# A change to a kernel

A Trainium2 kernel in raw Bass. Each change is traced through the code before it is run; then its result is given, and at the end why.

## The inputs

From the reference program:

~~~python
kernel_name = 'mk_macaron_d1_jaxref_r8_69a2a2'
_drawn_inputs = setup_inputs
def setup_inputs(seed: int=0):
    np.random.seed(seed)
    _w = jnp.asarray
    def _L0_attn_setup():
        import jax, jax.numpy as jnp
        import numpy as np
        COSINE_SIM_SCALE = 8.0
        LN_EPS = 1e-05
        HEADS = 8
        def _l2norm(t, eps=1e-12):
            return t * jax.lax.rsqrt(jnp.sum(t * t, axis=-1, keepdims=True) + eps)
        key = jax.random.key(seed)
        k1, k2, k3 = jax.random.split(key, 3)
        b, n, dim = (2, 256, 128)
        inner = 64
        return {'x': jax.random.normal(k1, (b, n, dim), dtype=jnp.float32), 'ln_w': jnp.ones((dim,), dtype=jnp.float32), 'ln_b': jnp.zeros((dim,), dtype=jnp.float32), 'w_qkv': jax.random.normal(k2, (dim, 3 * inner), dtype=jnp.float32) * 0.02, 'w_out': jax.random.normal(k3, (inner, dim), dtype=jnp.float32) * 0.02}
    _L0_attn_in = _L0_attn_setup()
    def _L0_ffn_setup():
        import jax, jax.numpy as jnp
        import numpy as np
        TEMPERATURE = 0.5
        CAPACITY_FACTOR = 1.25
        TOP_K = 1
        key = jax.random.key(seed)
        ks = jax.random.split(key, 5)
        B, S, D, H, E = (4, 256, 128, 256, 8)
        s = 0.02
        return {'x': jax.random.normal(ks[0], (B, S, D), jnp.float32), 'gate_w': jax.random.normal(ks[1], (E, D), jnp.float32) * s, 'gate_b': jnp.zeros((E,), jnp.float32), 'rms_w': jnp.ones((E,), jnp.float32), 'w1': jax.random.normal(ks[2], (E, D, H), jnp.float32) * s, 'b1': jnp.zeros((E, H), jnp.float32), 'w2': jax.random.normal(ks[3], (E, H, D), jnp.float32) * s, 'b2': jnp.zeros((E, D), jnp.float32)}
    _L0_ffn_in = _L0_ffn_setup()
    _d = {'L0_attn_x': _L0_attn_in['x'], 'L0_attn_ln_w': _L0_attn_in['ln_w'], 'L0_attn_ln_b': _L0_attn_in['ln_b'], 'L0_attn_w_qkv': _L0_attn_in['w_qkv'], 'L0_attn_w_out': _L0_attn_in['w_out'], 'L0_ffn_gate_w': _L0_ffn_in['gate_w'], 'L0_ffn_gate_b': _L0_ffn_in['gate_b'], 'L0_ffn_rms_w': _L0_ffn_in['rms_w'], 'L0_ffn_w1': _L0_ffn_in['w1'], 'L0_ffn_b1': _L0_ffn_in['b1'], 'L0_ffn_w2': _L0_ffn_in['w2'], 'L0_ffn_b2': _L0_ffn_in['b2']}
    _x0 = _d['L0_attn_x']
    _d['L0_attn_x'] = jax.random.normal(jax.random.fold_in(jax.random.key(seed), 1), (2, 1024, 128), dtype=_x0.dtype)
    del _x0
    return _d
def setup_inputs(seed=0):
    import zlib
    import numpy as np
    out = dict(_drawn_inputs(seed))
    spreads = {'L0_attn_ln_w': (1.0, 0.6),
     'L0_attn_ln_b': (0.0, 0.8),
     'L0_ffn_gate_b': (0.0, 0.8),
     'L0_ffn_rms_w': (1.0, 0.6),
     'L0_ffn_b1': (0.0, 0.1),
     'L0_ffn_b2': (0.0, 0.1)}
    factors = {'L0_attn_w_qkv': 4.813, 'L0_attn_w_out': 4.617, 'L0_ffn_gate_w': 8.0}
    for name, (base, spread) in spreads.items():
        noise = np.random.default_rng([zlib.crc32(name.encode()), seed]).standard_normal(out[name].shape)
        drawn = base * np.exp(spread * noise) if base else spread * noise
        out[name] = jnp.asarray(drawn.astype(out[name].dtype))
    for name, factor in factors.items():
        out[name] = (out[name] * factor).astype(out[name].dtype)
    return out
~~~

## The kernel

This version passes the check below. Parts that the changes do not touch are left out, as marked.

~~~python
from contextlib import ExitStack
import concourse.bass as bass
import numpy as np
from concourse import mybir
from concourse.alu_op_type import AluOpType as ALU
P = 128
BATCH, SEQ, DIM = 2, 1024, 128
TOKENS = BATCH * SEQ
TILES = TOKENS // P
GROUP_TILES = 4
GROUP = GROUP_TILES * P
GROUPS = TOKENS // GROUP
EXPERTS, HIDDEN = 8, 256
CHUNKS = EXPERTS * HIDDEN // P
# ... lines 15 to 18 left out
RING = 4
VECTOR_ROUNDS = ((1, 2, 5, 7, 11, 13, 15), (1, 3, 6, 7, 12, 13, 15))
HEADS, HEAD_DIM = 8, 8
INNER = HEADS * HEAD_DIM
QUADS = 2
ROW = 32
SPREAD = ROW // QUADS
BLOCKS = GROUP // ROW
SCALE = 8.0
LN_EPS = 1e-5
L2_EPS = 1e-12
RMS_EPS = float(np.finfo(np.float32).eps)
S_SETS = 3
P_SLOTS = 8
# ... lines 33 to 38 stand in the diff
          gate_product=3, gate_logits=4, gate_shift=9, gate_tanh=11, gate_weight=12, att_stats=(3, 4),
          att_aggregate=6, att_normalise=(9, 11), att_transpose=14, att_copy=13, att_qkv=15, qk_squares=0,
          qk_copy=1, qk_sums=0, qk_guesses=1, qk_high=10, qk_transpose=12, q_copy=12, k_copy=12)
AT_ZERO = dict(AT, ln_stats=(1, 2), ln_aggregate=3, ln_normalise=(5, 6), ln_low=11, gate_logits=6)
AT_THIRD = dict(AT, qk_transpose=13, q_copy=13, k_copy=13, ln_normalise=(2, 3), ln_transpose=5, ln_copy=5, ln_low=7,
# ... lines 44 to 48 left out
BANK_H, BANK_Y, BANK_LN, BANK_YT, BANK_GATE = 0, 4, 5, 5, 7
BANK_YT_LAST = 6
BANK_QT, BANK_KT = 6, 7
# ... lines 52 to 60 left out
def build(nc, x, ln_w, ln_b, w_qkv, w_out, gate_w, gate_b, rms_w, w1, b1, w2, b2, out):
    f32, f32r, f16 = mybir.dt.float32, mybir.dt.float32r, mybir.dt.float16
# ... lines 63 to 68 left out
    with ctx:
        def sb(name, shape, dt=f32):
            return ctx.enter_context(nc.sbuf_tensor(name, shape, dt))
        def sem(name):
            return ctx.enter_context(nc.semaphore(name))
# ... lines 74 to 119 left out
        qk_raw = sb("qk_raw", [P, GROUP_TILES, 2 * INNER])
        qkn = sb("qkn", [P, 2, GROUP_TILES * HEADS, HEAD_DIM])
        q_stack = sb("q_stack", [P, GROUP_TILES * HEADS, ROW], f16)
        k_stack = sb("k_stack", [P, GROUP_TILES * HEADS, ROW], f16)
        qT = sb("qT", [P, QUADS, TOKENS], f16)
        kT = sb("kT", [P, QUADS, TOKENS], f16)
# ... lines 126 to 131 left out
        ps = ctx.enter_context(nc.psum_tensor("ps", [P, 8, GROUP], f32))
# ... lines 133 to 143 left out
        bn_done, mv_done, var_done, rstd_done, xn_done, ln_t, xf_done = (
# ... lines 145 to 147 left out
        gate_mm, gate_logits_done, gate_self, gate_rms_done, gate_shifted, gate_tanh_done, gate_ready = (
            sem(n) for n in ("gate_mm", "gate_logits_done", "gate_self", "gate_rms_done", "gate_shifted", "gate_tanh_done",
# ... lines 150 to 153 left out
        y_evac, y_t, resid = sem("y_evac"), sem("y_t"), sem("resid")
        qkv_mm, qkv_copied, sq_done, seed_done, newton_done, qkn_done, hi16_done, stack_done, stack_t, qT_done, kT_done = (
            sem(n) for n in ("qkv_mm", "qkv_copied", "sq_done", "seed_done", "newton_done", "qkn_done", "hi16_done",
# ... lines 157 to 161 left out
        job_filled, job_emptied = sem("job_filled"), sem("job_emptied")
        units = [(b, qg, quad) for b in range(BATCH) for qg in range(Q_GROUPS) for quad in range(QUADS)]
        steps = []
        for u, (b, qg, quad) in enumerate(units):
            items = score_items(qg)
            for k, item in enumerate(items):
                for pair in range(2):
                    steps.append(dict(unit=u, b=b, qg=qg, quad=quad, pair=pair, item=item, first=(k == 0),
                                      last=(k == len(items) - 1), local=k,
# ... lines 171 to 176 left out
        quads_until_unit = [max(i for i, st in enumerate(steps) if st["unit"] == u) // 2 + 1 for u in range(len(units))]
        last_quad = [n - 1 for n in quads_until_unit]
        halves = ((0, 1), (2, 3))
        SEED_OPS = 4
# ... lines 181 to 188 stand in the diff
                (quad_steps, "project", (pairs - 1, None))]
        assert len({at for at, *_ in jobs}) == len(jobs)
        job_number = {(kind, arg): n for n, (_, kind, arg) in enumerate(jobs)}
        def score_set(s):
# ... lines 193 to 200 left out
        def pair_of_job(n):
            return steps[2 * min(jobs[n][0], quad_steps - 1)]["unit"] // QUADS
        def v_part(quad):
            return slice(SPREAD * quad, SPREAD * quad + HEAD_DIM)
        def v_of(tiles, quad):
            return v_ones[:, tiles, 4 * quad:4 * quad + 4, v_part(quad)]
# ... lines 207 to 226 left out
        def v_columns(qkv, quad):
            at = 2 * INNER + INNER // QUADS * quad
            return qkv[:, :, at:at + INNER // QUADS].rearrange("p t (h d) -> p t h d", h=4)
        def zero_fill(eng, tiles, done):
            eng.memset(v_ones[:, tiles, 0:4, HEAD_DIM + 1:ROW], 0.0).then_inc(done, 1)
# ... lines 232 to 238 stand in the diff
            return 3 if p >= LAST - 1 else 4
        def newton_until(p):
            return 3 * sum(newton_steps(i) for i in range(p + 1))
        def inverse_lengths(eng, p, rounds=range(3)):
            eng.wait_ge(seed_done, SEED_OPS * p + SEED_OPS)
            for step in rounds:
                done = newton_until(p - 1) + newton_steps(p) * step
                if done:
                    eng.wait_ge(newton_done, done)
                eng.tensor_tensor(newton[:, :, :], rnorm[:, :, :], rnorm[:, :, :], ALU.mult).then_inc(newton_done, 1)
                eng.wait_ge(newton_done, done + 1)
                eng.tensor_tensor(newton[:, :, :], newton[:, :, :], ss[:, :, :], ALU.mult).then_inc(newton_done, 1)
                eng.wait_ge(newton_done, done + 2)
                if newton_steps(p) == 3:
                    eng.scalar_tensor_tensor(rnorm[:, :, :], newton[:, :, :], 1.5, rnorm[:, :, :], ALU.subtract,
                                             ALU.mult).then_inc(newton_done, 1)
                else:
                    eng.tensor_scalar(newton[:, :, :], newton[:, :, :], 1.0, -1.5, ALU.mult, ALU.add).then_inc(newton_done, 1)
                    eng.wait_ge(newton_done, done + 3)
                    eng.tensor_tensor(rnorm[:, :, :], rnorm[:, :, :], newton[:, :, :], ALU.mult).then_inc(newton_done, 1)
        def low_features(eng, g):
# ... lines 260 to 269 stand in the diff
            for which in range(2):
                eng.tensor_tensor(
                    qkn[:, which, :, :].rearrange("p (t h) d -> p t h d", t=GROUP_TILES),
                    qk_raw[:, :, INNER * which:INNER * which + INNER].rearrange("p t (h d) -> p t h d", h=HEADS),
                    rnorm[:, :, HEADS * which:HEADS * which + HEADS].unsqueeze(3)
                    .to_broadcast([P, GROUP_TILES, HEADS, HEAD_DIM]), ALU.mult).then_inc(qkn_done, 1)
# ... lines 276 to 280 left out
        def low_parts(eng, p):
            eng.wait_ge(hi16_done, 2 * p + 2)
# ... lines 283 to 287 left out
        def _(sp):
# ... lines 289 to 299 left out
            sp.dma_start(small[0:CHUNKS, :], b1.rearrange("e (c p) -> (e c) p", p=P)).then_inc(small_in, 16)
            sp.dma_start(small[CHUNKS:CHUNKS + 1, :], ln_w.unsqueeze(0)).then_inc(small_in, 16)
            sp.dma_start(small[CHUNKS + 1:CHUNKS + 2, :], ln_b.unsqueeze(0)).then_inc(small_in, 16)
            sp.dma_start(small[CHUNKS + 2:SMALL, :], gate_w).then_inc(small_in, 16)
# ... lines 304 to 320 left out
            for g in range(GROUPS):
                for tiles in (halves if g == LAST else (range(GROUP_TILES),)):
                    t0, t1 = 4 * g + tiles[0], 4 * g + tiles[-1] + 1
                    sp.wait_ge(resid, GROUP_TILES * GROUPS + t1)
                    sp.dma_start(out_d[:, t0:t1, :], x_sb[:, t0:t1, :]).then_inc(out_stored, 16)
            sp.wait_ge(out_stored, 16 * (GROUPS + 1))
        @block.tensor
        def _(pe):
            def ln_transpose(kind, n, others):
                pe.wait_ge(xn_done[kind], GROUP_TILES * n + GROUP_TILES)
                pe.wait_ge(xf_done[kind], n)
                pe.wait_ge(xf_done[1 - kind], others)
                for i in range(GROUP_TILES):
                    m = pe.transpose(ps[:, BANK_LN, P * i:P * i + P], xn[:, kind, i, :], ident[:, :])
                m.then_inc(ln_t[kind], 1)
            def first_transposes(half, done):
                for i in halves[half]:
                    pe.wait_ge(xn_done[FFN], i + 1)
                    m = pe.transpose(ps[:, FIRST_BANKS[half], P * i:P * i + P], xn[:, FFN, i, :], ident[:, :])
                m.then_inc(done, 1)
            def gate_product(F):
                pe.wait_ge(xf_done[FFN], F + 1)
                pe.wait_ge(gate_logits_done, F)
# ... lines 344 to 350 left out
            def up(layer, F, c, g):
# ... lines 352 to 354 left out
                bank = ps[:, BANK_H + c % RING, :]
# ... lines 356 to 371 left out
                pe.matmul(bank, w1_hi[:, w], xT_lo[:, cols_g], start=False, stop=True).then_inc(up_done, 1)
            def down(layer, F, c):
# ... lines 374 to 378 left out
                else:
                    pe.wait_ge(gelu_done, CHUNKS * F + c + 1)
                if starts:
                    pe.wait_ge(w2_hi_ready, c // 4 + 1)
                pe.matmul(y, w2_hi[:, w], h_hi[:, c % RING, :], start=(c == 0), stop=False)
                if starts:
                    pe.wait_ge(w2_ready, c // 4 + 1)
                pe.matmul(y, w2_lo[:, w], h_hi[:, c % RING, :], start=False, stop=False)
                pe.wait_ge(split_done, CHUNKS * F + c + 1)
                pe.matmul(y, w2_hi[:, w], h_lo[:, c % RING, :], start=False, stop=(c == CHUNKS - 1)).then_inc(down_done, 1)
            def y_transposes(F, bank=BANK_YT, ln_groups=GROUPS, att_groups=LAST):
                pe.wait_ge(y_evac, F + 1)
                if bank == BANK_LN:
                    pe.wait_ge(xf_done[FFN], ln_groups)
# ... lines 393 to 399 stand in the diff
            def ffn_group(layer, g):
                F = GROUPS * layer + g
                last = isinstance(g, int) and g == LAST
                first = isinstance(g, int) and g == 0
                operands = layer == 0
                at = schedule(layer, g)
                for c in range(CHUNKS):
                    if c:
                        down(layer, F, c)
                    if c + LAG < CHUNKS:
                        up(layer, F, c + LAG, g)
                    elif not last:
                        up(layer, F + 1, c + LAG - CHUNKS, g + 1)
                    if c == 0:
                        if layer or not first:
                            pe.wait_ge(y_evac, F)
                        down(layer, F, 0)
                        if not first:
                            y_transposes(F - 1, ln_groups=F + 1, att_groups=g - 1 if operands else LAST)
                    if layer == 1 and first and c == 3:
# ... lines 420 to 426 stand in the diff
                            pe.wait_ge(job_emptied, len(jobs))
                        gate_product(F)
                    if c == at["ln_transpose"] and not last:
# ... lines 430 to 440 stand in the diff
                        pe.wait_ge(gelu_done, CHUNKS * GROUPS - 2)
                        scores(0)
                    if operands and last and c >= at["att_qkv"]:
# ... lines 444 to 461 stand in the diff
                m.then_inc(qkv_mm, 1)
            def transpose_stack(stack, bank):
                dst = ps[:, bank, :].bitcast(f16)
                for quad in range(QUADS):
                    for i in range(GROUP_TILES):
                        src = stack[:, HEADS * i + 4 * quad:HEADS * i + 4 * quad + 4, :].rearrange("p h r -> p (h r)")
                        m = pe.transpose(dst[:, GROUP * quad + P * i:GROUP * quad + P * i + P], src, ident16[:, :])
                return m
            def stack_transposes(p):
                pe.wait_ge(stack_done, 2 * p + 2)
                pe.wait_ge(qkv_copied, p + 1)
                pe.wait_ge(gate_logits_done, p + 3)
                pe.wait_ge(qT_done, p)
                pe.wait_ge(kT_done, p)
                transpose_stack(q_stack, BANK_QT)
                transpose_stack(k_stack, BANK_KT).then_inc(stack_t, 1)
            def scores(s):
# ... lines 479 to 481 left out
                for kt, q0, width, at in st["item"]:
                    k0 = SEQ * st["b"] + P * kt
                    qc = SEQ * st["b"] + GROUP * st["qg"] + q0
                    for hd in range(2):
                        j = 2 * st["pair"] + hd
                        rows = slice(ROW * j, ROW * j + ROW)
                        m = pe.matmul(ps[:, 2 * score_set(s) + hd, at:at + width], kT[rows, st["quad"], k0:k0 + P],
                                      qT[rows, st["quad"], qc:qc + width], start=True, stop=True)
                m.then_inc(scores_done, 1)
            def pv(k):
                s = 2 * k
                st = steps[s]
                pair = st["unit"] // QUADS
# ... lines 495 to 504 stand in the diff
                else:
                    pe.wait_ge(exp_done, s + 2)
                for n, (kt, q0, width, at) in enumerate(st["item"]):
                    for j in range(4):
                        m = pe.matmul(ps[ROW * j:ROW * j + ROW, bank, q0:q0 + width],
                                      v_ones[:, SEQ // P * st["b"] + kt, 4 * st["quad"] + j, :],
                                      probs[:, (s + j // 2) % P_SLOTS, j % 2, at:at + width],
                                      start=(opens and n == 0), stop=(closes and n == len(st["item"]) - 1))
                m.then_inc(pv_done, 1)
            def fill(n):
                _, kind, arg = jobs[n]
# ... lines 516 to 521 stand in the diff
                if kind in ("q_stack", "k_stack"):
                    pe.wait_ge(stack_done, 2 * arg + 2)
# ... lines 524 to 534 stand in the diff
                    pair, half = arg
                    pe.wait_ge(o_ready, pair + 1)
                    for tile in tiles if half is None else [tiles[i] for i in halves[half]]:
                        m = pe.matmul(bank[:, tile], o_feat[:, tile], wout_sb[:, :], start=True, stop=True)
                m.then_inc(job_filled, 1)
# ... lines 540 to 548 left out
            pe.transpose(ps[:, BANK_GATE, 0:SMALL], small[:, :], ident[0:SMALL, 0:SMALL])
            first_transposes(1, ln_t[FFN])
            pe.wait_ge(b2_in, 16)
            pe.matmul(ps[:, BANK_GATE, COL_B2:COL_B2 + 1], b2_sb[:, :], ones[0:EXPERTS, 0:1],
                      start=True, stop=True).then_inc(small_t, 1)
            keep_busy(2)
# ... lines 555 to 561 stand in the diff
                if k < quad_steps:
# ... lines 563 to 577 stand in the diff
                    if k == 0:
                        y_transposes(LAST, BANK_YT_LAST)
                if k >= PV_LAG:
                    if k == quad_steps + PV_LAG - 1:
# ... lines 582 to 589 left out
            for half, bank in enumerate((BANK_YT, BANK_YT_LAST)):
                pe.wait_ge(y_evac, 2 * GROUPS + half)
                if half == 0:
                    pe.wait_ge(xf_done[FFN], 2 * GROUPS)
# ... lines 594 to 597 left out
        def _(act):
            def ffn_features(layer, F, g):
                act.wait_ge(ln_t[FFN], F + 1 - layer)
                act.wait_ge(xT_ready, F)
                act.wait_ge(gate_mm, F)
                nc.scalar.activation(xf[:, FFN, :], ps[:, BANK_LN, :], ACT.Copy).then_inc(xf_done[FFN], 1)
                act.wait_ge(xf_done[FFN], F + 1)
                nc.scalar.activation(xT_hi[:, ds(g * GROUP, GROUP)], xf[:, FFN, :], ACT.Copy).then_inc(hi_done, 1)
            def affine_features(p):
                act.wait_ge(ln_t[ATT], p + 1)
                act.wait_ge(qkv_mm, p)
                nc.scalar.activation(xf[:, ATT, :], ps[:, BANK_LN, :], ACT.Identity, bias=cols[:, COL_LNB:COL_LNB + 1],
                                     scale=cols[:, COL_LNW:COL_LNW + 1]).then_inc(xf_done[ATT], 1)
            def qkv_halves(p):
                return [(half, ps[:, qkv_banks(p)[half], 0:384].rearrange("p (t c) -> p t c", t=2)) for half in range(2)]
            def square_qk(p):
                act.wait_ge(qkv_mm, p + 1)
                act.wait_ge(seed_done, SEED_OPS * p)
                for half, qkv in qkv_halves(p):
                    nc.scalar.activation(sq[:, 2 * half:2 * half + 2, :], qkv[:, :, 0:2 * INNER], ACT.Square).then_inc(sq_done, 1)
            def copy_qkv(p):
                act.wait_ge(qkn_done, 2 * p)
                for half, qkv in qkv_halves(p):
                    nc.scalar.activation(qk_raw[:, 2 * half:2 * half + 2, :], qkv[:, :, 0:2 * INNER], ACT.Copy)
                if p == 0:
                    act.wait_ge(const_self, 11)
                    act.wait_ge(v_zero, 3)
                for half, qkv in qkv_halves(p):
                    for quad in range(QUADS):
                        last = nc.scalar.activation(v_of(slice(4 * p + 2 * half, 4 * p + 2 * half + 2), quad),
                                                    v_columns(qkv, quad), ACT.Copy)
                last.then_inc(qkv_copied, 1)
            def copy_k(p):
                act.wait_ge(stack_t, p + 1)
                nc.scalar.activation(kT[:, :, GROUP * p:GROUP * p + GROUP],
                                     ps[:, BANK_KT, :].bitcast(f16).rearrange("p (a q) -> p a q", a=QUADS),
                                     ACT.Copy).then_inc(kT_done, 1)
            def high_stacks(p):
                act.wait_ge(qkn_done, 2 * p + 2)
                if p:
                    act.wait_ge(stack_t, p)
# ... lines 639 to 643 left out
            def gelu(layer, F, c):
# ... lines 645 to 652 left out
                if not vector_rounds(layer, c, F):
                    nc.scalar.activation(h_hi[:, slot, :], ps[:, BANK_H + slot, :], ACT.Gelu, bias=bias).then_inc(gelu_done, 1)
                else:
                    first.then_inc(gelu_done, 1)
            def exp_scores(s):
# ... lines 658 to 661 left out
                bank = 2 * score_set(s)
                nc.scalar.activation(probs[:, s % P_SLOTS, :, 0:width], ps[:, bank:bank + 2, 0:width], ACT.Exp,
                                     scale=SCALE).then_inc(exp_done, 1)
            def evacuate_y(F):
                act.wait_ge(down_done, CHUNKS * F + CHUNKS)
# ... lines 667 to 673 left out
            def ffn_group(layer, g):
                F = GROUPS * layer + g
                last = isinstance(g, int) and g == GROUPS - 1
                first = isinstance(g, int) and g == 0
                operands = layer == 0
                at = schedule(layer, g)
                for c in range(CHUNKS):
# ... lines 681 to 694 left out
                    if operands and g >= 2:
                        if c == at["qk_squares"]:
                            square_qk(g - 2)
                        if c == at["qk_copy"]:
                            copy_qkv(g - 2)
                        if c == at["qk_high"]:
# ... lines 701 to 707 stand in the diff
                    if c == at["gate_tanh"]:
                        gate_tanh_of(F)
            def weight_hi(k):
                part = slice(PART * k, PART * k + PART)
# ... lines 712 to 717 left out
            nc.scalar.activation(xT_hi[:, 0:GROUP // 2], ps[:, BANK_LN, 0:GROUP // 2], ACT.Copy).then_inc(first_half_hi, 1)
            act.wait_ge(ln_t[FFN], 1)
            nc.scalar.activation(xT_hi[:, GROUP // 2:GROUP], ps[:, FIRST_BANKS[1], GROUP // 2:GROUP], ACT.Copy).then_inc(hi_done, 1)
# ... lines 721 to 726 left out
            copied.then_inc(xf_done[FFN], 1)
# ... lines 728 to 737 left out
        def _(dve):
# ... lines 739 to 744 left out
                dve.wait_ge(bn_done[kind], GROUP_TILES * n + GROUP_TILES)
                dve.wait_ge(rstd_done[kind], n)
            def aggregate(kind, tiles=range(GROUP_TILES)):
                for i in tiles:
# ... lines 749 to 755 stand in the diff
            def per_tile(v):
                return v.unsqueeze(2).to_broadcast([P, GROUP_TILES, EXPERTS])
            def per_expert(v):
                return v.unsqueeze(1).to_broadcast([P, GROUP_TILES, EXPERTS])
            def gate_logits(F):
                dve.wait_ge(gate_mm, F + 1)
                dve.transpose(gate_rows[:, :, :].rearrange("p t r -> p (t r)"),
                              ps[:, BANK_GATE, 0:GROUP_TILES * ROW]).then_inc(gate_logits_done, 1)
                dve.wait_ge(gate_logits_done, F + 1)
# ... lines 765 to 802 left out
            def residual(F, g, tiles=range(GROUP_TILES), bank=BANK_YT, transposed=1):
                dve.wait_ge(y_t, F + transposed)
                dve.wait_ge(gate_ready, 5 * F + 5)
                for i in tiles:
                    xi = x_tile(g, i)
                    dve.scalar_tensor_tensor(xi, ps[:, bank, P * i:P * i + P], gate_half[:, i:i + 1], xi,
                                             ALU.mult, ALU.add).then_inc(resid, 1)
            def square_sums(p):
                dve.wait_ge(sq_done, 2 * p + 2)
                if p:
                    dve.wait_ge(newton_done, newton_until(p - 1))
                dve.tensor_reduce(ss[:, :, :].rearrange("p t h -> p (t h)"),
                                  sq[:, :, :].rearrange("p t (h d) -> p (t h) d", d=HEAD_DIM), AX.X, ALU.add).then_inc(seed_done, 1)
            def guesses(p):
                done = SEED_OPS * p
                dve.wait_ge(seed_done, done + 1)
                dve.tensor_scalar(ss[:, :, :], ss[:, :, :], L2_EPS, 0.5, ALU.add, ALU.mult).then_inc(seed_done, 1)
                dve.wait_ge(seed_done, done + 2)
                dve.tensor_scalar(seed[:, :, :], ss[:, :, :].bitcast(mybir.dt.int32), 1, None,
                                  ALU.arith_shift_right).then_inc(seed_done, 1)
                dve.wait_ge(seed_done, done + 3)
                if p:
# ... lines 825 to 856 stand in the diff
            def copy_q(p):
                dve.wait_ge(stack_t, p + 1)
                dve.tensor_copy(qT[:, :, GROUP * p:GROUP * p + GROUP],
                                ps[:, BANK_QT, :].bitcast(f16).rearrange("p (a q) -> p a q", a=QUADS)).then_inc(qT_done, 1)
            def ffn_group(layer, g):
                F = GROUPS * layer + g
                last = isinstance(g, int) and g == LAST
                first = isinstance(g, int) and g == 0
                operands = layer == 0
                at = schedule(layer, g)
                second, third = (layer == 0 and g == i for i in (1, 2))
                for c in range(CHUNKS):
# ... lines 869 to 901 left out
                    if operands and g >= 1:
# ... lines 903 to 905 left out
                        if c == at["att_aggregate"]:
                            wait_stats(ATT, g - 1)
                            aggregate(ATT)
                        for half in range(2):
                            if c == at["att_normalise"][half]:
                                normalise(ATT, g - 1, g - 1, halves[half])
                    if operands and g >= 2:
                        if c == at["qk_sums"]:
# ... lines 914 to 927 stand in the diff
                        if c == 3:
                            empty(len(jobs) - 1)
                        if c == 4:
                            dve.wait_ge(job_emptied, len(jobs))
                    if c == at["ln_low"] and not last:
# ... lines 933 to 970 left out
            def output(pair):
                dve.wait_ge(pv_done, quads_until_unit[QUADS * pair + QUADS - 1])
                dve.transpose(o_blocks[:, :, :].rearrange("p b r -> p (b r)"), ps[:, output_bank(pair), :]).then_inc(o_copied, 1)
                dve.wait_ge(o_copied, pair + 1)
                split_rows = o_blocks[:, :, :].rearrange("p b (q s) -> p b q s", q=QUADS)
                dve.reciprocal(rden[:, :, :], split_rows[:, :, :, HEAD_DIM]).then_inc(rden_done, 1)
                dve.wait_ge(rden_done, pair + 1)
# ... lines 978 to 983 left out
                dve.wait_ge(o_scaled_done, pair + 1)
                if pair:
                    dve.wait_ge(job_filled, job_number["project", (pair - 1, 1)] + 1)
                dve.transpose(o_feat[:, :], o_scaled[:, :, :].rearrange("p b r -> p (b r)")).then_inc(o_ready, 1)
            def empty(n):
                _, kind, arg = jobs[n]
                bank = ps[:, job_bank(n), :]
                dve.wait_ge(job_filled, n + 1)
                if kind == "q_stack":
                    dve.tensor_copy(qT[:, :, GROUP * arg:GROUP * arg + GROUP],
                                    bank.bitcast(f16).rearrange("p (a q) -> p a q", a=QUADS)).then_inc(job_emptied, 1)
# ... lines 995 to 1008 stand in the diff
                elif kind == "ffn_ln":
                    dve.wait_ge(gate_mm, GROUPS)
                    dve.tensor_copy(xf[:, FFN, :], bank).then_inc(xf_done[FFN], 1)
                    dve.wait_ge(xf_done[FFN], GROUPS + 1)
                    dve.tensor_copy(xT_hi[:, 0:GROUP], bank).then_inc(job_emptied, 1)
                elif kind == "project":
                    pair, half = arg
                    b, qg, _ = units[QUADS * pair]
                    t0 = SEQ // P * b + GROUP_TILES * qg
                    first, end = (0, GROUP_TILES) if half is None else (halves[half][0], halves[half][1] + 1)
                    xi = x_sb[:, t0 + first:t0 + end, :].rearrange("p t d -> p (t d)")
                    dve.tensor_tensor(xi, bank[:, P * first:P * end], xi, ALU.add).then_inc(job_emptied, 1)
# ... lines 1021 to 1026 left out
            for i in halves[0]:
                dve.tensor_scalar(xn[:, FFN, i, :], x_tile(0, i), mean_var[:, FFN, i, 0:1], rstd[:, FFN, i:i + 1],
                                  ALU.subtract, ALU.mult).then_inc(xn_done[FFN], 1)
# ... lines 1030 to 1032 left out
            dve.tensor_copy(cols[:, 0:SMALL + 1], ps[:, BANK_GATE, 0:SMALL + 1]).then_inc(cols_ready, 1)
# ... lines 1034 to 1040 left out
                split(0, 0, c)
            ffn_groups(nc.vector, 0, lambda g: ffn_group(0, g))
            residual(LAST, LAST, bank=BANK_YT_LAST)
            dve.wait_ge(resid, GROUP_TILES * GROUPS)
# ... lines 1045 to 1065 stand in the diff
                    guesses(LAST)
                if (kind, arg) == ("k_stack", LAST - 1):
                    inverse_lengths(dve, LAST)
                    unit_vectors(dve, LAST)
                    stacks(LAST)
                if kind == "ffn_ln":
                    dve.wait_ge(job_emptied, n + 1)
                    low_features(dve, 0)
            dve.wait_ge(job_emptied, len(jobs) - 1)
# ... lines 1075 to 1080 left out
        def _(pool):
# ... lines 1082 to 1086 left out
            def ln_once(n):
# ... lines 1088 to 1090 left out
                pool.wait_ge(xn_done[FFN], GROUP_TILES * n)
                power(rstd[:, FFN, :], var_eps[:, FFN, :]).then_inc(rstd_done[FFN], 1)
            def ln_twice(n):
                pool.wait_ge(mv_done[ATT], GROUP_TILES * n + GROUP_TILES)
                pool.tensor_scalar(var_eps[:, ATT, :], mean_var[:, ATT, :, 1], 1.0 + LN_EPS, LN_EPS * LN_EPS,
                                   ALU.mult, ALU.add).then_inc(var_done[ATT], 1)
                pool.wait_ge(var_done[ATT], n + 1)
                pool.wait_ge(xn_done[ATT], GROUP_TILES * n)
                power(rstd[:, ATT, :], var_eps[:, ATT, :]).then_inc(rstd_done[ATT], 1)
# ... lines 1100 to 1102 left out
            def ffn_group(layer, g):
                F = GROUPS * layer + g
                last = isinstance(g, int) and g == LAST
# ... lines 1106 to 1126 left out
            pool.memset(stack_words(q_stack), 0.0).then_inc(const_self, 1)
            pool.memset(stack_words(k_stack), 0.0).then_inc(const_self, 1)
            pool.memset(wout_sb[:, :], 0.0).then_inc(const_self, 1)
            for quad in range(QUADS):
                one = SPREAD * quad + HEAD_DIM
                pool.memset(v_ones[:, :, 4 * quad:4 * quad + 4, one:one + 1], 1.0).then_inc(const_self, 1)
# ... lines 1133 to 1146 left out
            pool.wait_ge(xn_done[FFN], GROUP_TILES)
# ... lines 1148 to 1181 left out
~~~

## The check

Each version is built for the chip and then run in the instruction-level simulator with its race detector on. The run must end, and the outputs must be finite and agree with the reference within bounds. A version can fail by a data race, a semaphore race, a deadlock, NaN or inf, wrong values, a read of memory that it has not written, or a refusal by the build. The simulator fills memory that was never written with NaN and refuses most reads of bytes that still belong to an earlier tile. The race detector takes semaphore waits and drains, with what follows from them, as order. Queue order serves between TensorE's matmuls and transposes, except in the row-tile case below; on another engine it does not order a compute instruction's write after an earlier compute instruction's read, whatever the distance. It also counts as data races, when nothing orders them, two engines on one PSUM bank and 32-partition quadrant, reads included; two matmuls from different row tiles of one tiling mode into one bank and quadrant; and two Pool instructions in which different Q7 cores both read or both write the same 16 partitions, the cores being counted from each operand's start partition. A wait on an engine's compute instruction covers its earlier compute instructions. Most reads of SBUF or PSUM bytes last written under another tensor's name are refused, padding included.

## Change 1, to the kernel above

~~~diff
--- before.py
+++ after.py
@@ -33,6 +33,7 @@
 PV_LAG = 3
 FFN, ATT = 0, 1
 Q_GROUPS = SEQ // GROUP
+FIRST_JOB = 2
 LAST = GROUPS - 1
 AT = dict(ln_stats=(0, 1), ln_aggregate=3, ln_normalise=(5, 7), ln_transpose=9, ln_copy=9, ln_low=10, residual=(0, 1),
           next_stats=(12, 13), next_aggregate=14,
@@ -181,8 +182,9 @@
         pairs = len(units) // QUADS
         first_of_pair = [0] + [quads_until_unit[QUADS * i - 1] for i in range(1, pairs)]
         q1, q2, q3 = first_of_pair[1:]
-        jobs = [(q1, "ln", LAST), (q1 + 1, "project", (0, 0)), (q1 + 2, "project", (0, 1)),
-                (q1 + 5, "qkv", 0), (q1 + 6, "qkv", 1), (q1 + 7, "q_stack", LAST - 1), (q1 + 8, "k_stack", LAST - 1),
+        jobs = [(0, "q_stack", 1), (1, "k_stack", 1), (2, "ln", 2), (3, "qkv", (2, 0)), (4, "qkv", (2, 1)),
+                (q1, "ln", LAST), (q1 + 1, "project", (0, 0)), (q1 + 2, "project", (0, 1)),
+                (q1 + 5, "qkv", (LAST, 0)), (q1 + 6, "qkv", (LAST, 1)), (q1 + 7, "q_stack", LAST - 1), (q1 + 8, "k_stack", LAST - 1),
                 (q1 + 12, "q_stack", LAST), (q2 + 1, "k_stack", LAST),
                 (q2 + 4, "project", (1, 0)), (q2 + 5, "project", (1, 1)),
                 (q3 + 1, "project", (2, 0)), (q3 + 2, "project", (2, 1)), (q3 + 5, "ffn_ln", 0),
@@ -232,7 +234,7 @@
             eng.memset(v_ones[:, tiles, 4:8, 0:SPREAD], 0.0).then_inc(done, 1)
             eng.memset(v_ones[:, tiles, 4:8, SPREAD + HEAD_DIM + 1:ROW], 0.0).then_inc(done, 1)
         def qkv_banks(p):
-            return (BANK_LN, BANK_QT) if p == LAST - 1 else (BANK_QT, BANK_KT)
+            return BANK_QT, BANK_KT
         def stack_words(stack):
             return stack[:, :, :].rearrange("p h r -> p (h r)").bitcast(f32)
         def newton_steps(p):
@@ -260,10 +262,10 @@
             part = ds(g * GROUP, GROUP)
             eng.tensor_tensor(xT_lo[:, part], xf[:, FFN, :], xT_hi[:, part].bitcast(f32), ALU.subtract).then_inc(xT_ready, 1)
         def unit_vectors(eng, p):
-            if p < LAST:
+            if p < FIRST_JOB:
                 eng.wait_ge(qkv_copied, p + 1)
             else:
-                eng.wait_ge(job_emptied, job_number["qkv", 1] + 1)
+                eng.wait_ge(job_emptied, job_number["qkv", (p, 1)] + 1)
             if p:
                 eng.wait_ge(stack_done, 2 * p)
             eng.wait_ge(newton_done, newton_until(p))
@@ -393,7 +395,8 @@
                     if att_groups:
                         pe.wait_ge(xf_done[ATT], att_groups)
                 else:
-                    pe.wait_ge(qkv_copied, LAST)
+                    pe.wait_ge(qkv_copied, FIRST_JOB)
+                    pe.wait_ge(qT_done, 1)
                 for i in range(GROUP_TILES):
                     m = pe.transpose(ps[:, bank, P * i:P * i + P], yT[:, P * i:P * i + P], ident[:, :])
                 m.then_inc(y_t, 1)
@@ -420,7 +423,7 @@
                         fill(len(jobs) - 1)
                     if c == at["gate_product"]:
                         if operands and g >= 3:
-                            pe.wait_ge(kT_done, g - 2)
+                            pe.wait_ge(kT_done, 1)
                         if operands and g >= 2:
                             pe.wait_ge(qkv_copied, g - 1)
                         if layer == 1 and first:
@@ -430,11 +433,11 @@
                         if layer or not first:
                             pe.wait_ge(resid, GROUP_TILES * F)
                         ln_transpose(FFN, F + 1, max(g - 1, 0) if layer == 0 else LAST)
-                    if operands and g >= 1 and c == at["att_transpose"]:
+                    if operands and 1 <= g <= FIRST_JOB and c == at["att_transpose"]:
                         pe.wait_ge(resid, GROUP_TILES * F)
                         ln_transpose(ATT, g - 1, min(g + 2, GROUPS))
-                    if operands and g >= 2 and c == at["qk_transpose"]:
-                        stack_transposes(g - 2)
+                    if operands and g == 2 and c == at["qk_transpose"]:
+                        stack_transposes(0)
                     if operands and last and c == at["first_scores"]:
                         pe.wait_ge(qT_done, 1)
                         pe.wait_ge(kT_done, 1)
@@ -444,18 +447,15 @@
                         if c == at["att_qkv"]:
                             pe.wait_ge(gelu_done, CHUNKS * GROUPS)
                         scores(1 + c - at["att_qkv"])
-                    if operands and g >= 1 and c == at["att_qkv"]:
+                    if operands and 1 <= g <= FIRST_JOB and c == at["att_qkv"]:
                         qkv_products(g - 1)
             def qkv_products(p):
                 if p == 0:
                     pe.wait_ge(wqkv_in, 16)
                 pe.wait_ge(xf_done[ATT], p + 1)
-                if p == LAST - 1:
-                    pe.wait_ge(qT_done, p)
-                else:
-                    pe.wait_ge(gate_logits_done, p + 2)
-                    pe.wait_ge(qT_done, p)
-                    pe.wait_ge(kT_done, p)
+                pe.wait_ge(gate_logits_done, p + 2)
+                pe.wait_ge(qT_done, p)
+                pe.wait_ge(kT_done, p)
                 for i in range(GROUP_TILES):
                     m = pe.matmul(ps[:, qkv_banks(p)[i // 2], 192 * (i % 2):192 * (i % 2) + 192], xf[:, ATT, P * i:P * i + P],
                                   wqkv_sb[:, :], start=True, stop=True)
@@ -495,10 +495,9 @@
                 bank = output_bank(pair)
                 opens, closes = st["first"] and st["quad"] == 0, st["last"] and st["quad"] == QUADS - 1
                 if opens and pair == 0:
-                    pe.wait_ge(kT_done, LAST - 1)
-                if opens and pair == 1:
-                    pe.wait_ge(resid, GROUP_TILES * GROUPS)
-                if opens and pair > 1:
+                    pe.wait_ge(qkv_copied, FIRST_JOB)
+                    pe.wait_ge(gate_logits_done, GROUPS)
+                if opens and pair:
                     pe.wait_ge(job_emptied, sum(at < k for at, *_ in jobs))
                 if st["diagonal"]:
                     pe.wait_ge(mask_done, masks_until[s + 1])
@@ -516,6 +515,8 @@
                 bank = ps[:, job_bank(n), :]
                 if n:
                     pe.wait_ge(job_emptied, n)
+                else:
+                    pe.wait_ge(resid, GROUP_TILES * GROUPS)
                 if n == 0 or pair_of_job(n) != pair_of_job(n - 1):
                     pe.wait_ge(o_copied, pair_of_job(n))
                 tiles = [slice(P * i, P * i + P) for i in range(GROUP_TILES)]
@@ -524,11 +525,11 @@
                     m = transpose_stack(q_stack if kind == "q_stack" else k_stack, job_bank(n))
                 elif kind in ("ln", "ffn_ln"):
                     norm = ATT if kind == "ln" else FFN
-                    pe.wait_ge(xn_done[norm], GROUP_TILES * (LAST + 1 if kind == "ln" else GROUPS + 1))
+                    pe.wait_ge(xn_done[norm], GROUP_TILES * (arg + 1 if kind == "ln" else GROUPS + 1))
                     for i, tile in enumerate(tiles):
                         m = pe.transpose(bank[:, tile], xn[:, norm, i, :], ident[:, :])
                 elif kind == "qkv":
-                    for i in halves[arg]:
+                    for i in halves[arg[1]]:
                         m = pe.matmul(bank[:, 192 * (i % 2):192 * (i % 2) + 192], xf[:, ATT, tiles[i]], wqkv_sb[:, :],
                                       start=True, stop=True)
                 elif kind == "project":
@@ -555,7 +556,6 @@
             for c in range(LAG):
                 up(0, 0, c, 0)
             ffn_groups(nc.tensor, 0, lambda g: ffn_group(0, g))
-            pe.wait_ge(qT_done, 2)
             pe.wait_ge(wout_in, 16 * HEADS)
             next_job = 0
             for k in range(quad_steps + PV_LAG):
@@ -563,15 +563,14 @@
                     st = steps[2 * k]
                     if st["first"]:
                         p = Q_GROUPS * st["b"] + st["qg"]
-                        if p < GROUPS // 2:
-                            pe.wait_ge(kT_done, p + 1)
-                        else:
+                        if p:
                             pe.wait_ge(job_emptied, job_number["k_stack", p] + 1)
                     for s in (2 * k, 2 * k + 1):
                         if s < 4:
                             continue
                         if s == 4:
-                            pe.wait_ge(qkv_copied, LAST)
+                            pe.wait_ge(resid, GROUP_TILES * LAST)
+                            pe.wait_ge(xf_done[ATT], FIRST_JOB)
                             pe.wait_ge(y_evac, GROUPS)
                             pe.wait_ge(xf_done[FFN], GROUPS)
                         scores(s)
@@ -701,7 +700,7 @@
                             high_stacks(g - 2)
                         if c == at["k_copy"] and not last:
                             copy_k(g - 2)
-                    if operands and g >= 1 and c == at["att_copy"]:
+                    if operands and 1 <= g <= FIRST_JOB and c == at["att_copy"]:
                         affine_features(g - 1)
                     if c == at["ln_copy"] and not last:
                         ffn_features(layer, F + 1, g + 1)
@@ -749,7 +748,10 @@
                     dve.bn_aggr(mean_var[:, kind, i, :], bn_part[:, kind, i, :]).then_inc(mv_done[kind], 1)
             def normalise(kind, n, g, tiles=range(GROUP_TILES), jobs_before=0):
                 dve.wait_ge(rstd_done[kind], n + 1)
-                dve.wait_ge(ln_t[kind], n - jobs_before)
+                if kind == ATT and n > FIRST_JOB:
+                    dve.wait_ge(job_filled, job_number["ln", n - 1] + 1)
+                else:
+                    dve.wait_ge(ln_t[kind], n - jobs_before)
                 for i in tiles:
                     dve.tensor_scalar(xn[:, kind, i, :], x_tile(g, i), mean_var[:, kind, i, 0:1], rstd[:, kind, i:i + 1],
                                       ALU.subtract, ALU.mult).then_inc(xn_done[kind], 1)
@@ -825,32 +827,12 @@
                     dve.wait_ge(qkn_done, 2 * p)
                 dve.tensor_scalar(rnorm[:, :, :].bitcast(mybir.dt.int32), seed[:, :, :], -1.0, float(0x5F3759DF - (1 << 22)),
                                   ALU.mult, ALU.add).then_inc(seed_done, 1)
-            def copy_k(p):
-                dve.wait_ge(stack_t, p + 1)
-                dve.tensor_copy(kT[:, :, GROUP * p:GROUP * p + GROUP],
-                                ps[:, BANK_KT, :].bitcast(f16).rearrange("p (a q) -> p a q", a=QUADS)).then_inc(kT_done, 1)
-            def copy_qkv(p):
-                dve.wait_ge(qkv_mm, p + 1)
-                dve.wait_ge(qkn_done, 2 * p)
-                halves_qkv = [ps[:, bank, 0:384].rearrange("p (t c) -> p t c", t=2) for bank in qkv_banks(p)]
-                for half, qkv in enumerate(halves_qkv):
-                    dve.tensor_copy(qk_raw[:, 2 * half:2 * half + 2, :], qkv[:, :, 0:2 * INNER])
-                for half, qkv in enumerate(halves_qkv):
-                    for quad in range(QUADS):
-                        last = dve.tensor_copy(v_of(slice(4 * p + 2 * half, 4 * p + 2 * half + 2), quad), v_columns(qkv, quad))
-                last.then_inc(qkv_copied, 1)
             def own_squares(p):
-                if p == LAST:
-                    dve.wait_ge(job_emptied, job_number["qkv", 1] + 1)
-                else:
-                    dve.wait_ge(qkv_copied, p + 1)
+                dve.wait_ge(job_emptied, job_number["qkv", (p, 1)] + 1)
                 dve.tensor_tensor(sq[:, :, :], qk_raw[:, :, :], qk_raw[:, :, :], ALU.mult).then_inc(sq_done, 2)
             def stacks(p):
                 dve.wait_ge(qkn_done, 2 * p + 2)
-                if p == LAST:
-                    dve.wait_ge(job_filled, job_number["k_stack", p - 1] + 1)
-                else:
-                    dve.wait_ge(stack_t, p)
+                dve.wait_ge(job_filled, job_number["k_stack", p - 1] + 1)
                 for dst, which in high_parts():
                     dve.tensor_copy(dst, twice(which)).then_inc(hi16_done, 1)
                 low_parts(dve, p)
@@ -914,14 +896,8 @@
                             square_sums(g - 2)
                         if c == at["qk_guesses"]:
                             guesses(g - 2)
-                        if c == at["q_copy"]:
+                        if c == at["q_copy"] and not last:
                             copy_q(g - 2)
-                    if operands and last and c == CHUNKS - 1:
-                        copy_k(g - 2)
-                        copy_qkv(g - 1)
-                        own_squares(g - 1)
-                        square_sums(g - 1)
-                        guesses(g - 1)
                     if layer == 1 and first:
                         if c == 0:
                             output(pairs - 1)
@@ -995,14 +971,18 @@
                 elif kind == "k_stack":
                     dve.tensor_copy(kT[:, :, GROUP * arg:GROUP * arg + GROUP], bank.bitcast(f16).rearrange("p (a q) -> p a q", a=QUADS)).then_inc(job_emptied, 1)
                 elif kind == "ln":
-                    dve.wait_ge(qkv_mm, LAST)
+                    if arg == FIRST_JOB:
+                        dve.wait_ge(qkv_mm, FIRST_JOB)
+                    else:
+                        dve.wait_ge(job_filled, job_number["qkv", (arg - 1, 1)] + 1)
                     dve.tensor_scalar(xf[:, ATT, :], bank, cols[:, COL_LNW:COL_LNW + 1], cols[:, COL_LNB:COL_LNB + 1],
                                       ALU.mult, ALU.add).then_inc(job_emptied, 1)
                 elif kind == "qkv":
-                    dve.wait_ge(qkn_done, 2 * LAST)
+                    p, half = arg
+                    dve.wait_ge(qkn_done, 2 * p)
                     qkv = bank[:, 0:384].rearrange("p (t c) -> p t c", t=2)
-                    t0 = GROUP_TILES * LAST + halves[arg][0]
-                    dve.tensor_copy(qk_raw[:, halves[arg][0]:halves[arg][1] + 1, :], qkv[:, :, 0:2 * INNER])
+                    t0 = GROUP_TILES * p + halves[half][0]
+                    dve.tensor_copy(qk_raw[:, halves[half][0]:halves[half][1] + 1, :], qkv[:, :, 0:2 * INNER])
                     for quad in range(QUADS):
                         last = dve.tensor_copy(v_of(slice(t0, t0 + 2), quad), v_columns(qkv, quad))
                     last.then_inc(job_emptied, 1)
@@ -1045,21 +1025,26 @@
             stats(ATT, LAST, range(GROUP_TILES))
             wait_stats(ATT, LAST)
             aggregate(ATT)
-            inverse_lengths(dve, LAST - 1)
-            normalise(ATT, LAST, LAST)
             for n, (at, kind, arg) in enumerate(jobs[:-1]):
-                if n == 0 or pair_of_job(n) != pair_of_job(n - 1):
+                if n and pair_of_job(n) != pair_of_job(n - 1):
                     output(pair_of_job(n) - 1)
                 if kind == "ffn_ln":
                     normalise(FFN, GROUPS, 0)
                 empty(n)
-                if kind == "ln":
-                    unit_vectors(dve, LAST - 1)
+                if (kind, arg) == ("ln", 2):
+                    normalise(ATT, LAST, LAST)
+                if (kind, arg) == ("qkv", (2, 1)):
+                    own_squares(2)
+                    square_sums(2)
+                    guesses(2)
+                if (kind, arg) == ("ln", LAST):
+                    inverse_lengths(dve, 2)
                 if (kind, arg) == ("project", (0, 1)):
-                    stacks(LAST - 1)
+                    unit_vectors(dve, 2)
+                    stacks(2)
                     dve.wait_ge(job_emptied, n + 1)
                     first_stats(GROUPS)
-                if (kind, arg) == ("qkv", 1):
+                if (kind, arg) == ("qkv", (LAST, 1)):
                     own_squares(LAST)
                     square_sums(LAST)
                 if (kind, arg) == ("q_stack", LAST - 1):
~~~

### Trace

1. The hunks in order.
 - `FIRST_JOB = 2` is added.
 - The job list gains five entries at 0..4, and `qkv` args become `(p, half)`.
 - `qkv_banks` always returns banks 6 and 7.
 - `unit_vectors` waits `qkv_copied` only for p < 2.
 - `y_transposes` into bank 6 waits `qkv_copied` 2 and `qT_done` 1.
 - `gate_product` waits `kT_done` 1 for g >= 3.
 - PE's in-group `ln_transpose(ATT, ...)` and `qkv_products` are cut to g = 1, 2, and `stack_transposes` to g = 2.
 - `qkv_products` loses its special case.
 - `pv` and `fill` get new opening waits (`qkv_copied`, `gate_logits_done`, `job_emptied`, `resid`).
 - `fill` takes the new args.
 - The PE tail drops `qT_done` 2; scores wait `job_emptied` for p >= 1, and step 4 waits `resid` 12 and `xf_done[ATT]` 2.
 - ACT's `affine_features` is cut to g = 1, 2.
 - DVE's `normalise` waits `job_filled` for n = 3.
 - DVE loses `copy_k`, `copy_qkv` and the end-of-group block.
 - `empty` handles "ln" and "qkv" per p, and the DVE tail is reordered.

2. Jobs and banks. Jobs 0 and 1 stack-transpose p = 1, job 2 is ln 2, and jobs 3 and 4 are qkv of p = 2. `job_bank` is not printed. Could job 0 overwrite bank 6 while it is still read? `y_transposes(LAST, BANK_YT_LAST)` fills bank 6, the residual reads it, and `fill(0)` waits `resid` 16, which the residual of F = 3 brings from 12 to 16. Before that, bank 6 held qkv of p = 1; ACT reads it in `square_qk(1)` and `copy_qkv(1)` in g = 3, and `qkv_copied` reaches 2 after both. That closes it.

3. Bank 7. `pv` opening pair 0 waits `qkv_copied` 2 and `gate_logits_done` 4. The gate matmul of F = 3 waits `kT_done` 1 and `qkv_copied` g-1 = 2, and its only shown reader of bank 7 is the DVE transpose that brings `gate_logits_done` to 4. Every shown bank-7 reader precedes one of the two waits.

4. Scores at s = 4 and on. Which banks they take is in left-out lines; banks 4 and 5 are the suspects. Bank 4 is read by `evacuate_y` (`y_evac` 4). Bank 5 is read by FFN feature copies (`xf_done[FFN]` 4), by `affine_features` 0 and 1 (`xf_done[ATT]` 2) and by residuals F = 0..2 (`resid` 12). All four waits stand at s == 4.

5. Data of p = 1. `stack_t` now totals 1. Its printed waiters are `copy_q(0)`, ACT's `copy_k(0)` (not last) and `high_stacks(1)`, which needs 1. `copy_q` gained `and not last`, so p = 1 is not waited for there. `q_stack` of p = 1 is transposed after `stack_done` 4. Scores of p = 1 wait `job_emptied` 2, covering qT as job 0 and kT as job 1. V tiles of p = 1 come from ACT under `qkv_copied` 2.

6. Data of p = 2. xn: `normalise(ATT, 2, 2)` in g = 3 waits `ln_t[ATT]` 2, and `ln_transpose` runs for p = 0, 1, so 2 is reached. Job 2 waits `xn_done[ATT]` 12. Its `empty` overwrites xf[ATT] after `qkv_mm` 2, when PE has finished reading. Jobs 3 and 4 read xf after `job_emptied` 3 and 4. qk_raw is overwritten after `qkn_done` 4, so `unit_vectors(1)` is finished. `own_squares(2)` waits `job_emptied` 5 and takes `sq_done` to 6, which `square_sums(2)` waits for. `stacks(2)` waits `job_filled` 2, so both p = 1 stacks have been read. No unordered access appears.

7. p = 3. `normalise(ATT, 3, 3)` waits `job_filled` 3 and stands after `empty(2)`, so it can pass. The "ln" job of p = 3 waits `job_filled` 5, which qkv (2,1) supplies. `inverse_lengths(dve, 2)` follows `guesses(2)`, whose four increments take `seed_done` to 12. No cycle appears.

8. Counts after the reductions. `kT_done` and `qT_done` now total 1 each: printed waiters need 1, or p = 0, 1 in `qkv_products` and p = 0 in `stack_transposes`. `qkv_mm` and `qkv_copied` total 2: printed waits ask at most 2. What of `xf_done[ATT]`? The printed increment is in `affine_features`, `...then_inc(xf_done[ATT], 1)`. It formerly ran for g = 1, 2, 3 and gave 3. It now runs for `1 <= g <= FIRST_JOB`, that is p = 0 and 1, and gives 2. The jobs of kind "ln" write xf[ATT] but increment `job_emptied`, not `xf_done[ATT]`.

9. Who waits for more than 2? In layer 0, g = 3, `y_transposes(F - 1, ..., att_groups=g - 1)` asks 2, which is met. `ln_transpose(FFN, F + 1, max(g - 1, 0) if layer == 0 else LAST)` asks at most 1 in layer 0. In layer 1 the same line passes `LAST`. GROUPS = 2048 / 512 = 4, so LAST = 3. Inside, `pe.wait_ge(xf_done[1 - kind], others)` with kind FFN is `xf_done[ATT] >= 3`. Layer 1, g = 0 is not last, so PE meets this wait there, with the semaphore at 2.

10. Can another increment bring it to 3? Each p adds one: `qkv_products(p)` asks `xf_done[ATT]` p + 1, and the earlier total of 3 equalled LAST exactly. The other shown increments of `xf_done`, in `ffn_features`, the first-group copy and the `ffn_ln` job, are all on FFN. A left-out increment on ATT cannot be ruled out line by line, but one would have broken those per-p counts. `y_transposes` in layer 1 carries the same `att_groups` = LAST = 3 into `pe.wait_ge(xf_done[ATT], att_groups)`, a second unmet wait.

11. Consequence. The Trainium skill's architecture page says that each engine has its own instruction stream and synchronises only through semaphores, so a wait for a value no instruction will bring holds PE's stream. `ln_t[FFN]` for layer 1 group 1 then never comes. ACT's `ffn_features` waits on it, and no further up products or outputs follow. The run cannot end.

12. Weighing. The bank hand-overs, the job chain and the p = 1 and p = 2 data are ordered by the printed waits. The certain fault, on every schedule, is PE's layer-1 wait for `xf_done[ATT]` 3 when only two increments remain. The forecast is a hang in the second layer's first group.

Verdict before the run: it deadlocks (chance of passing: 4 in 100).

### Result

The version deadlocked.

~~~text
DeadlockException: Deadlock detected!
simulate(): machine quiescent with 41 timeline(s) still parked — deadlock:
  core 0 I-1620: parked on SemWait { wait: SyncWait { sync_type: semaphore, id: 144, ant_name: Some("xf_done_att"), wait_mode: sem_ge_imm, wait_value: Some(3), wait_reg: None }, receive_overhead_ns: 29 }
  core 0 I-1644: parked on Devi
~~~

## Trying a fix

Steps 8 to 10 found it: I-1620 waits on xf_done_att for 3 (LAST), while affine_features now brings 2. Both layer-1 uses and the default of att_groups must ask FIRST_JOB; job_emptied orders the later ln jobs. The message is cut at I-1644.

~~~diff
--- before.py
+++ after.py
@@ -389,5 +389,5 @@
                 pe.wait_ge(split_done, CHUNKS * F + c + 1)
                 pe.matmul(y, w2_hi[:, w], h_lo[:, c % RING, :], start=False, stop=(c == CHUNKS - 1)).then_inc(down_done, 1)
-            def y_transposes(F, bank=BANK_YT, ln_groups=GROUPS, att_groups=LAST):
+            def y_transposes(F, bank=BANK_YT, ln_groups=GROUPS, att_groups=FIRST_JOB):
                 pe.wait_ge(y_evac, F + 1)
                 if bank == BANK_LN:
@@ -419,5 +419,5 @@
                         down(layer, F, 0)
                         if not first:
-                            y_transposes(F - 1, ln_groups=F + 1, att_groups=g - 1 if operands else LAST)
+                            y_transposes(F - 1, ln_groups=F + 1, att_groups=g - 1 if operands else FIRST_JOB)
                     if layer == 1 and first and c == 3:
                         fill(len(jobs) - 1)
@@ -433,5 +433,5 @@
                         if layer or not first:
                             pe.wait_ge(resid, GROUP_TILES * F)
-                        ln_transpose(FFN, F + 1, max(g - 1, 0) if layer == 0 else LAST)
+                        ln_transpose(FFN, F + 1, max(g - 1, 0) if layer == 0 else FIRST_JOB)
                     if operands and 1 <= g <= FIRST_JOB and c == at["att_transpose"]:
                         pe.wait_ge(resid, GROUP_TILES * F)
~~~

Both layer-1 waits now ask 2, which affine_features(0) and affine_features(1) supply in layer 0. The reads of the ln jobs for p = 2 and 3 are covered by the job_emptied waits of later fills, so no order is lost. The remaining risk is a left-out wait with an old count, or a race later in layer 1 that the deadlock hid. The printed counts show neither. Chance of passing: 82 in 100.

The patched version passed the check.

The message names one wait for `xf_done_att` 3. That both layer-1 waits were unmet follows from the printed count, since the patch changed them together. The pass shows no further fault under the check; the version was not run on a chip. The patch cures it and gives up no overlap: PE has already waited for 2 at `s == 4`. "the default of att_groups must ask FIRST_JOB" is false: no printed caller reads the default, and no run tested that hunk alone. Dropping both layer-1 waits is another possible mend.

## Why change 1 failed

The rule comes from the code: a `wait_ge` needs increments that add up to its value. Before the change the third `affine_features`, at g = 3, brought the third increment that the lines that pass `LAST` wait for. A value of 2 covers both in-group ATT transposes that still use `BANK_LN`. A chip would hang too, since the Trainium skill's page on hangs lists unsatisfiable waits as a cause (not run).

The trace in hindsight. The forecast was right, by the right cause. The deciding steps 8 and 9 hold.

Step 10's argument is false in one clause: a left-out ATT increment "would have broken those per-p counts". The waits `xf_done[ATT]` p + 1 now ask only 1 and 2, so an increment after `affine_features(1)` would break none of them. The deadlock settles that doubt.

Step 7 miscounts in one clause: `guesses(2)` increments `seed_done` three times, and the fourth increment is that of `square_sums(2)`; the total of 12 stands.

Steps 2 to 4 rest partly on unprinted `job_bank`, `output_bank` and score banks. The patched version keeps those job and bank lines and passes.

To carry over. When a change moves some rounds of a producer to another path with another semaphore, recount the old semaphore's total and check every wait on it, including those in later layers that pass a constant such as `LAST`.
